# A change to a kernel

A Trainium2 kernel in raw Bass. Each change is traced through the code before it is run; then its result is given, and at the end why.

## The inputs

The reference program's inputs, by name, type and shape:

~~~text
x: float32 [32, 56, 128]
ctx_1024: float32 [32, 1500, 128]
L0_attn_Wq: float32 [128, 128]
L0_attn_Wk: float32 [128, 128]
L0_attn_Wv: float32 [128, 128]
L0_attn_Wa: float32 [128, 16]
L0_attn_Wg: float32 [128, 128]
L0_attn_Wo: float32 [128, 128]
L0_attn_A_log: float32 [16]
L0_attn_dt_bias: float32 [16]
L0_attn_rms_w: float32 [8]
L0_xattn_Wq: float32 [128, 128]
L0_xattn_bq: float32 [128]
L0_xattn_Wk: float32 [128, 128]
L0_xattn_bk: float32 [128]
L0_xattn_Wv: float32 [128, 128]
L0_xattn_bv: float32 [128]
L0_ffn_Wr: float32 [8, 128]
L0_ffn_Wg: float32 [8, 512, 128]
L0_ffn_Wu: float32 [8, 512, 128]
L0_ffn_Wd: float32 [8, 128, 512]
L1_attn_wq: float32 [128, 128]
L1_attn_wk: float32 [128, 128]
L1_attn_wv: float32 [128, 128]
L1_attn_wo: float32 [128, 128]
L1_xattn_Wq: float32 [128, 128]
L1_xattn_bq: float32 [128]
L1_xattn_Wk: float32 [128, 128]
L1_xattn_bk: float32 [128]
L1_xattn_Wv: float32 [128, 128]
L1_xattn_bv: float32 [128]
L1_xattn_Wo: float32 [128, 128]
L1_xattn_bo: float32 [128]
L1_ffn_router_w: float32 [128, 8]
L1_ffn_w1: float32 [8, 128, 512]
L1_ffn_b1: float32 [8, 512]
L1_ffn_w2: float32 [8, 512, 128]
L1_ffn_b2: float32 [8, 128]
L1_ffn_sw1: float32 [128, 512]
L1_ffn_sb1: float32 [512]
L1_ffn_sw2: float32 [512, 128]
L1_ffn_sb2: float32 [128]
~~~

## The kernel

This version passes the check below. Parts that the changes do not touch are left out, as marked.

~~~python
from contextlib import ExitStack
import numpy as np
import concourse.bass as bass
from concourse import mybir
F32 = mybir.dt.float32
F32R = mybir.dt.float32r
ALU = mybir.AluOpType
ACT = mybir.ActivationFunctionType
AX_X = mybir.AxisListType.X
B, L, D = 32, 56, 128
NT = B * L
S = 1500
# ... lines 13 to 310 left out
                            mm = nc.tensor.matmul(g.ps[:, 2 + k, 0:CW], c_["after"], dm[u][:, 8 * k:8 * k + 8, :], start=True, stop=True)
# ... lines 312 to 994 left out
                        q = p - 2
                        p_turned.wait(act, q)
                        pved.wait(act, q - 1)
                        p_copied.inc(nc.scalar.copy(pt[:].rearrange("p (a n) i -> p a (n i)", a=2), g.ps[:, 2:4, :]))
                    if scores:
                        v_out.wait(act, p)
                        pved.wait(act, p - 2)
                        v_copied.inc(nc.scalar.copy(vs[u][:], g.bank(0)[:, 0:2 * D].rearrange("p (k d) -> p k d", k=2)))
                staged(act, PAIRS, slot)
            @block.vector
            def _(dve):
                for u in range(2):
                    nc.vector.memset(pp[u][:], 0.0).then_inc(padded, 1)
                dve.wait_ge(padded, 2)
                give(dve, hidden, peaked, summed, divided, own, reduced)
                def slot(p, u, h, scores, weights, sums):
                    if scores:
                        scored.wait(dve, p)
                        divided.wait(dve, p - 2)
                        hidden.inc(nc.vector.tensor_tensor(ss[u][:].rearrange("p (n h) i -> p n h i", n=2),
                                                           g.ps[:, 4:6, 0:CW].rearrange("p n (h i) -> p n h i", i=L),
                                                           spread(spread(c_["hide"], 1, 8), 1, 2), ALU.add))
                        hidden.wait(dve, p)
                        centred.wait(dve, p - 2)
                        peaked.inc(nc.vector.tensor_reduce(st[:, u, 0, :], ss[u][:], AX_X, ALU.max))
                    if weights:
                        q, a = p - 1, ss[1 - u]
                        exped.wait(dve, q)
                        summed.inc(nc.vector.tensor_reduce(st[:, 1 - u, 1, :], a[:], AX_X, ALU.add))
                        summed.wait(dve, q, 1)
                        summed.inc(nc.vector.reciprocal(st[:, 1 - u, 2, :], st[:, 1 - u, 1, :]))
                        summed.wait(dve, q, 2)
                        p_turned.wait(dve, q - 2)
                        divided.inc(nc.vector.tensor_tensor(pp[1 - u][:, :, 0:L], a[:], spread(st[:, 1 - u, 2, :], 2, L), ALU.mult))
                    if sums:
                        q = p - 2
                        pved.wait(dve, q)
                        reduced.wait(dve, q - 1)
                        mask = c_["head_in_group"].rearrange("p (n v) -> p v n", v=2)
                        for k in range(2):
                            t = nc.vector.tensor_tensor(om[:, k], g.ps[:, 6:8, k * 2 * L:(k + 1) * 2 * L].rearrange("p v (n i) -> p v n i", i=L),
                                                        spread(mask, 3, L), ALU.mult)
                        own.inc(t)
                        own.wait(dve, q)
                        reduced.inc(nc.vector.tensor_reduce(ot[:, bass.ds(q * (2 * L), 2 * L)].rearrange("p (k i) -> p k i", k=2),
                                                            om[:].rearrange("p k v n i -> p k i (v n)"), AX_X, ALU.add))
                staged(dve, PAIRS, slot)
                reduced.wait(dve, PAIRS - 1)
        project_back(g, "roto", g.w["RwoT"][:], ot[:])
def head_attention(g):
    nc, c_ = g.nc, g.c
    scale = DH ** -0.5
    QW = HG * L
    V9 = DH + 1
    PEAKS = 2 * G * 3
    with ExitStack() as ctx:
        sem = lambda n: g.semaphore(f"hat_{n}")
        flow = lambda n, per=1: Flow(sem(n), per)
        sb = lambda n, s, t=F32: ctx.enter_context(nc.sbuf_tensor(f"hat_{n}", s, t))
        ct = [sb(f"ct{u}", [128, S]) for u in range(2)]
        kf, kl = sb("kf", [128, S]), sb("kl", [128, S], F32R)
        kh = [sb(f"kh{u}", [128, S], F32R) for u in range(2)]
        qn = sb("qn", [128, L], F32R)
        qm = [sb(f"qm{u}", [128, HG, L], F32R) for u in range(2)]
        k3 = [sb(f"k3{u}", [128, G, S], F32R) for u in range(2)]
        q3 = [sb(f"q3{u}", [128, G, QW], F32R) for u in range(2)]
        qf, qs = sb("qf", [96, G, L]), sb("qs", [96, G, L], F32R)
        vs = [sb(f"vs{u}", [SW, ST, H, V9]) for u in range(2)]
        pb = [sb(f"pb{k}", [SW, H * L]) for k in range(3)]
        tops, top = sb("tops", [128, 2 * G, 3]), sb("top", [128, 2 * G])
        om, on, rc = sb("om", [128, 3, L]), sb("on", [128, 2, L]), sb("rc", [128, 2, L])
        ot = sb("ot", [128, 2, NT])
        loaded, placed = ([sem(f"{n}{u}") for u in range(2)] for n in ("loaded", "placed"))
        (n_out, n_copied, n_spread, k_full, v_out, v_copied, q_out, q_split, q_spread, peak_out, peaked, topped, top_out, shifted, k_out, k_high, k_low,
         scored, exped, summed, own, picked, sum_out, inverted, normed) = (flow(n, k) for n, k in (
            ("n_out", 1), ("n_copied", 1), ("n_spread", 1), ("k_full", 3),
            ("v_out", 3), ("v_copied", 3), ("q_out", 1), ("q_split", 3), ("q_spread", 1), ("peak_out", PEAKS), ("peaked", PEAKS),
            ("topped", 1), ("top_out", 1), ("shifted", 1), ("k_out", 3), ("k_high", 3), ("k_low", 3),
            ("scored", ST), ("exped", ST), ("summed", ST), ("own", 1), ("picked", 2), ("sum_out", 1), ("inverted", 1), ("normed", 1)))
        projected, filled, added, biased = sem("projected"), sem("filled"), sem("added"), sem("biased")
# ... lines 1075 to 1081 stand in the diff
            @block.sync
            def _(sp):
                def slot(p, u, h, keys, maxima, sums):
                    if keys:
                        v_out.wait(sp, p - 2)
                        k_out.wait(sp, p - 2)
                        sp.dma_start(ct[u][:], g.d["ctxT"][p]).then_inc(loaded[u], 16)
                    if maxima:
                        q = p - 1
                        k_high.wait(sp, q)
                        k_low.wait(sp, q)
                        scored.wait(sp, q - 2)
                        for n, part in enumerate((kh[1 - u], kl, kh[1 - u])):
                            for j in range(G):
                                sp.dma_start(k3[1 - u][32 * n:32 * n + 32, j, :].bitcast(F32), part[32 * j:32 * j + 32, :].bitcast(F32)).then_inc(placed[1 - u], 16)
                staged(sp, B, slot)
            @block.tensor
            def _(pe):
                give(pe, n_out, v_out, q_out, peak_out, top_out, k_out, scored, summed, sum_out)
                pe.wait_ge(filled, 7)
                def sum_weights(q):
                    picked.wait(pe, q)
                    normed.wait(pe, q - 1)
                    nc.tensor.matmul(g.bank(MISC)[:, SUMS:SUMS + L], c_["spread_sum"], on[:, 0, :], start=True, stop=True)
                    sum_out.inc(nc.tensor.matmul(g.bank(MISC)[:, SUMS + L:SUMS + 2 * L], c_["spread_sum4"], on[:, 1, :], start=True, stop=True))
                def peaks(q, u, m0, n):
                    for m in range(m0, m0 + n):
                        peaked.wait(pe, *((q, m - 1) if m >= 2 else (q - 1, PEAKS - 1 + m)))
                        if m == 1:
                            shifted.wait(pe, q - 1)
                        j, r, c = peak_of(m)
                        peak_out.inc(nc.tensor.matmul(g.bank(PK + m % 2)[0:2 * L, 0:SB], qm[1 - u][32 * j:32 * j + 32, 2 * r:2 * r + 2, :],
                                                      kh[1 - u][32 * j:32 * j + 32, c * SB:(c + 1) * SB], start=True, stop=True))
                def weigh(q, u, t):
                    exped.wait(pe, q, t + 1)
                    if t == 0:
                        picked.wait(pe, q - 1)
                        v_copied.wait(pe, q)
                    for n, w in ((0, 3), (3, 1)):
                        for j in range(G):
                            mm = nc.tensor.matmul(g.bank(PV)[32 * j:32 * j + V9 * w, n * L:(n + w) * L],
                                                  vs[u][:, t, HG * j + n:HG * j + n + w, :].rearrange("p h e -> p (h e)"),
                                                  pb[t % 3][:, (HG * j + n) * L:(HG * j + n + w) * L],
                                                  start=(t == 0 and n == 0), stop=(t == ST - 1), skip_group_check=True)
                    summed.inc(mm)
                def slot(p, u, h, keys, maxima, sums):
                    for t in range(ST):
                        if sums:
                            q = p - 2
                            if t == 0:
                                q_spread.wait(pe, q)
                                shifted.wait(pe, q)
                                pe.wait_ge(placed[u], 12 * 16 * h)
                            exped.wait(pe, *((q, t - 1) if t >= 2 else (q - 1, ST - 1 + t)))
                            for j in range(G):
                                mm = nc.tensor.matmul(g.bank(2 * (t % 2) + j // 2)[0:SW, (j % 2) * QW:(j % 2 + 1) * QW],
                                                      k3[u][:, j, t * SW:(t + 1) * SW], q3[u][:, j, :], start=True, stop=True)
                            scored.inc(mm)
                        if maxima:
                            if t == 0:
                                n_spread.wait(pe, p - 1)
                                k_high.wait(pe, p - 1)
                            peaks(p - 1, u, BEFORE[t], min(2, AT[t]))
                        if maxima and 0 <= t - V_AT < 3:
                            n = t - V_AT
                            if n == 0:
                                k_full.wait(pe, p - 1)
                            else:
                                v_copied.wait(pe, p - 1, n)
                            for i in range(4 * n, 4 * n + 4):
                                mm = nc.tensor.matmul(g.bank(MISC)[0:SW, (i % 4) * D:(i % 4 + 1) * D], ct[1 - u][:, i * SW:(i + 1) * SW],
                                                      g.w["HWvT"][:], start=True, stop=True)
                            v_out.inc(mm)
                        if t == Q_AT:
                            if maxima:
                                v_copied.wait(pe, p - 1, 3)
                                for j in range(G):
                                    mm = nc.tensor.matmul(g.bank(MISC)[0:96, j * L:(j + 1) * L], g.w["HWq3"][:, 96 * j:96 * j + 96],
                                                          g.xn[:, bass.ds((p - 1) * L, L)], start=True, stop=True)
                                q_out.inc(mm)
# ... lines 1162 to 1180 left out
                        if maxima:
                            peaks(p - 1, u, BEFORE[t] + min(2, AT[t]), AT[t] - min(2, AT[t]))
# ... lines 1183 to 1575 left out
~~~

## The check

Each version is built for the chip and then run in the instruction-level simulator with its race detector on. The run must end, and the outputs must be finite and agree with the reference within bounds. A version can fail by a data race, a semaphore race, a deadlock, NaN or inf, wrong values, a read of memory that it has not written, or a refusal by the build. The simulator fills memory that was never written with NaN and refuses most reads of bytes that still belong to an earlier tile.

## Change 1, to the kernel above

~~~diff
--- before.py
+++ after.py
@@ -1075,7 +1075,7 @@
         MISC, PV, PK, LAST = 7, 6, 4, 5
         NEXT, SUMS = G * L, G * L + L
         V_AT, Q_AT, K_AT = 1, 5, 7
-        AT = [2, 3, 3, 3, 2, 1, 2, 3, 3, 2, 0, 0]
+        AT = [1, 2, 3, 3, 3, 2, 1, 3, 3, 3, 0, 0]
         BEFORE = [sum(AT[:t]) for t in range(ST)]
         peak_of = lambda m: (m % G, (m // G) % 2, m // (2 * G))
         with nc.Block() as block:
~~~

### Trace

1. One hunk, one line: `AT = [2, 3, 3, 3, 2, 1, 2, 3, 3, 2, 0, 0]` becomes `[1, 2, 3, 3, 3, 2, 1, 3, 3, 3, 0, 0]`. `BEFORE` is derived from it. These lists say which peak matmuls `m` are issued in step `t`. They touch banks PK and PK+1 (4 and 5) and the semaphores `peaked`, `peak_out` and `shifted`. No shape, buffer or engine changes.

2. Does the count still match `PEAKS = 2 * G * 3`? `pe.wait_ge(placed[u], 12 * 16 * h)` counts 3 parts times G DMAs, so G is 4 and PEAKS is 24. The old sum is 2+3+3+3+2+1+2+3+3+2 = 24. The new sum is 1+2+3+3+3+2+1+3+3+3 = 24. The list still has 12 entries. New `BEFORE` is 0,1,3,6,9,12,14,15,18,21,24,24, where the old one was 0,2,5,8,11,13,14,16,19,22,24,24.

3. Is each m issued exactly once and in order? The two calls are `peaks(p - 1, u, BEFORE[t], min(2, AT[t]))` and `peaks(p - 1, u, BEFORE[t] + min(2, AT[t]), AT[t] - min(2, AT[t]))`.
   - t=0: m=0, then an empty second call.
   - t=1: m=1,2.
   - t=2: m=3,4, then 5.
   - t=4: m=9,10, then 11.
   - t=6: m=14.
   - t=9: m=21,22, then 23.
   - t=10 and 11: none.

   All of 0..23 appear once, ascending.

4. Can a peak overwrite a bank still being read? `peaked.wait(pe, *((q, m - 1) if m >= 2 else (q - 1, PEAKS - 1 + m)))` depends on m alone. For m=2 it needs one reduction of q, which is m=0, the last user of bank 4. For m=11 it needs ten, through m=9, the last user of bank 5. For m=23 it needs 22, through m=21. For m=0 it needs 23 of the preceding item, through its m=22 in bank 4. The bank protection therefore moves with the matmul.

5. m=1 moves from t=0 to t=1. It waits on `shifted.wait(pe, q - 1)`, which is item p-2. In the same slot the sums branch at t=0 already executes `shifted.wait(pe, q)` with q=p-2. That requirement is met before t=1 on the tensor queue, so the later place adds no new dependence.

6. Are the operands present at the moved places? At t=0, `n_spread.wait(pe, p - 1)` and `k_high.wait(pe, p - 1)` precede the first peak, so `qm[1 - u]` and `kh[1 - u]` are covered for every later t as well. The last read of these stays in t=9. Any writer gated on the tenth step or on `peak_out` sees the same final count of 24.

7. Could the new mix with the MISC work cause a cycle? V parts run at t=1,2,3, q at t=5, and K starts at `K_AT = 7`. V at t=1 now follows m=1,2, while at t=2 and t=3 three peaks remain, as before. At t=5 there are two peaks (12,13), both ahead of the q matmuls. The q matmuls need `v_copied` 3, whose V part was issued at t=3.

8. t=4 and t=9 gain a trailing third peak. m=11 needs only reductions through m=9, and m=23 only through m=21. Both belong to peaks issued earlier on the tensor queue, so these waits do not themselves demand anything issued later.

9. The consuming engine's order of reductions and other work is in left-out lines (from 1183). If that order follows `AT` and `BEFORE`, it moves with the lists. If it is fixed by step, a cycle would depend on lines not printed. Nothing printed hard-codes the old distribution. The form `BEFORE[t] + min(2, AT[t])` is written for general counts.

10. Does `LAST = 5` collide with the later m=23? Old m=22,23 were both issued at t=9, and new m=21..23 are too, so all peaks still end before t=10. The next write to bank 5 by a peak is m=1, guarded by `shifted`. Same-engine matmuls start and complete in program order, as the Trainium skill's TensorE page states.

11. The change reads as a rebalancing of peak matmuls over steps with the total kept. The riskiest new access is m=23 in bank 5 after the second half of t=9, closed by `peaked.wait(pe, q, 22)`. The remaining doubt is a deadlock in the unprinted vector order. The forecast is a pass.

Verdict before the run: it passes the check (chance of passing: 87 in 100).

### Result

The version passed the check.

## Why change 1 passed

A near version deadlocked:

~~~text
DeadlockException: Deadlock detected!
simulate(): machine quiescent with 10 timeline(s) still parked — deadlock:
  Core 0: DVE waits for PE, PE waits for DVE.
  The program has branches, so an instruction said to be still to come may never run.
  Core 0: DVE is stuck at I-8950 (TensorReduce, kernel.py:1314): hat_peak_out (Sem113) is 71 and must be >= 72. PE I-6501 (Matmult, kernel.py:1113) would add 1, but comes 8 instructions after I-6489, where PE is stuck; 114 more instructions would add to it.
[cut]
~~~

From that version to this one:

~~~diff
--- before.py
+++ after.py
@@ -1076,5 +1076,5 @@
         NEXT, SUMS = G * L, G * L + L
         V_AT, Q_AT, K_AT = 1, 5, 7
-        AT = [2, 2, 3, 3, 2, 2, 2, 2, 3, 2, 0, 0]
+        AT = [1, 2, 3, 3, 3, 2, 1, 3, 3, 3, 0, 0]
         BEFORE = [sum(AT[:t]) for t in range(ST)]
         peak_of = lambda m: (m % G, (m // G) % 2, m // (2 * G))
~~~

`AT` must issue exactly `PEAKS = 2 * G * 3` peak matmuls per item, and `PEAKS` is 24 because `12 * 16 * h` counts 3 parts times G = 4. This follows from the code. The new list sums 1+2+3+3+3+2+1+3+3+3 = 24, and `BEFORE` runs 0, 1, 3, 6, 9, 12, 14, 15, 18, 21, so m = 0 to 23 are each issued once, in order. The bank waits `peaked.wait(pe, *((q, m - 1) if m >= 2 else (q - 1, PEAKS - 1 + m)))` depend on m, not on t, and so move with the matmuls.

The near version's list `[2, 2, 3, 3, 2, 2, 2, 2, 3, 2, 0, 0]` sums to 23, so m = 23 is never issued and `peak_out` loses one increment per item. Its run shows the DVE parked with `hat_peak_out` at 71 where 72 = 3 * 24 is needed. The message counts 1 + 114 = 115 peak instructions still to come, which is five full lists of 23, so PE has issued none of the next item's peaks. The 71 is then likely two items of starting credit from `give` (48), whose body is not printed, plus the first item's 23. The vector engine thus waits for an item's last peak while PE, ahead of the next item's first peak, is stuck on a wait for the DVE. Which wait holds PE is not printed.

On a chip. No chip run of this version is shown, and a pass in the simulator leaves that open.

The trace in hindsight. The forecast was right. Step 2 decided it: the count against `PEAKS`, 24 for the old list and 24 for the new, with step 3 confirming that each m from 0 to 23 is issued once. Step 9 rested on left-out lines for the vector engine's order, and step 10 on the unprinted use of `LAST`. The pass settles both doubts, and the deadlock doubt of step 11, for this version in the simulator. The trace did not state that a sum below 24 would starve `peak_out`, which is what the near version's message shows.

To carry over. When a schedule list that spreads a fixed number of semaphore-counted matmuls over steps is edited, add the list up against the per-item count the semaphores assume, and check that the prefix sums issue every index once.
